# A change to a kernel

A Trainium2 kernel in Tile for eight cores. Each change is traced through the code before it is run; then its result is given, and at the end why.

## The inputs

From the reference program:

~~~python
kernel_name = 'mk_xattn_ffn_d2_seqx_r4_4dfbb6'
~~~

The reference program's inputs, by name, type and shape, before any split over the cores:

~~~text
x: bfloat16 [4, 512, 512]
ctx_2048: bfloat16 [4, 512, 512]
L0_xattn_Wi: bfloat16 [1536, 16]
L0_xattn_bi: bfloat16 [16]
L0_xattn_Wf: bfloat16 [1536, 16]
L0_xattn_bf: bfloat16 [16]
L0_xattn_ln_scale: bfloat16 [512]
L0_ffn_router_w: bfloat16 [16, 512]
L0_ffn_e_bias: bfloat16 [16]
L0_ffn_gate_up_proj: bfloat16 [16, 384, 512]
L0_ffn_down_proj: bfloat16 [16, 512, 192]
L0_ffn_shared_gate_w: bfloat16 [192, 512]
L0_ffn_shared_up_w: bfloat16 [192, 512]
L0_ffn_shared_down_w: bfloat16 [512, 192]
L1_ffn_w_gate: bfloat16 [2048, 512]
L1_ffn_w_up: bfloat16 [2048, 512]
L1_ffn_w_down: bfloat16 [512, 2048]
~~~

## The kernel

This version passes the check below.

~~~python
import math
import ml_dtypes
import numpy as np
from concourse import bass, mybir
from concourse.replica_groups import get_cc_xor_peer_info
BF = mybir.dt.bfloat16
F32 = mybir.dt.float32
FH = mybir.dt.float16
ACT = mybir.ActivationFunctionType
OP = mybir.AluOpType
AX = mybir.AxisListType
ALL8 = [list(range(8))]
BATCH = ("core_a", "core_b")
EIGHT = ("core_a", "core_b", "hbm")
BIG = 1.0e30
QS = 1.0 / math.sqrt(32.0)
LQS = math.log(QS)
def input_shard_spec():
    return {
        "x": (BATCH, None, None),
        "ctx_2048": (BATCH, None, None),
        "L0_ffn_gate_up_proj": (EIGHT, None, None),
        "L0_ffn_down_proj": (EIGHT, None, None),
        "L1_ffn_w_gate": (EIGHT, None),
        "L1_ffn_w_up": (EIGHT, None),
        "L1_ffn_w_down": (None, EIGHT),
    }
ORDER = (
    "warm st0 st1 rs0 nm0 rs1 tx0 ex0.S st2 nm1 tc0 tc1 ec0.S f0 tx1 tc2 tc3 st3 rs2 rs3 nm2 ec1.S nm3 "
    "ex1.V f1 tx2 tx3 ec2.S ec3.V ex2.V ex3.V g0 ls0 mn0 g1 cn0 ls1 fc0 mn1 av0 pu0 f2 f3 f4 f5 ce0.S cn1 "
    "fc1 mc0 av1 ce1.S amg mc1 pd0 f6 f7 f8 f9 f10 epd0.S am1 qb am2 nR am3 E1 am4 E2 E3 E4 qk00 f11 dx00 "
    "et0 epu0.V bc0 ev0 ks0 ks1 qs0 ks2 qs1 qs2 da00 qk01 dx01 cm00 cn2 da01 qk02 dx02 cm01 ce2.S da02 "
    "qk03 dx03 fm cm02 cn3 da03 ce3.S qt0 eq0.S sp00 sp01 sm00 sm01 cm03 E5 qk10 dx10 et1 da10 ev1 dx11 "
    "cb0 qk11 da11 sq0 cm10 dx12 qk12 cm11 da12 dx13 qt1 eq1.S cm12 qk13 da13 sp10 sp11 sm10 sm11 qt2 "
    "eq2.S cm13 cb1 vr0 rv0 sq1 xm0 xg0 xv0 vr1 F0 F1 rv1 pu1 pws pd1 epd1.S pwd xm1 xg1 xv1 ews.S F2 F3 "
    "F4 F5 F6 F7 F8 F9 F10 F11 F12 ys1 ys0 yr1 yr0 yh1 yh0 ewd.S tbl ty1 F13 ty0 ey1.V ey0.V epu1.S bc1 "
    "yf0 yl0 pws1 ews1.V pwd1 ewd1.V yf1 yl1 F14 F15 "
).split()
def kernel(tc, ins, outs):
    nc = tc.nc
    V, S, G, T, Y = nc.vector, nc.scalar, nc.gpsimd, nc.tensor, nc.sync
    out = outs[0]
    cst = np.zeros((128, 128 + 128 + 132 + 16 + 16), np.float32)
    cst[:, 0:128] = np.eye(128)
    t_i, s_i = np.meshgrid(np.arange(128), np.arange(128), indexing="ij")
    cst[:, 128:256] = np.where(t_i <= s_i, 0.0, -BIG)
    ctr = np.eye(128, dtype=np.float32)
    for j in range(4):
        cst[32 * j:32 * j + 32, 256 + 33 * j:256 + 33 * j + 33] = 1.0
        ctr[32 * j:32 * j + 32, 32 * j:32 * j + 32] -= 1.0 / 32
    for j in range(3):
        cst[32 * j:32 * j + 16, 388:404] = np.eye(16)
    cst[:, 404:420] = -cst[:, 388:404]
    cst_d = nc.inline_tensor(cst.astype(ml_dtypes.bfloat16), name="cst_bf")
    csh_d = nc.inline_tensor(np.concatenate([np.eye(128, dtype=np.float32), ctr], 1).astype(np.float16), name="cst_fh")
    id_d = nc.inline_tensor(np.eye(16, dtype=np.float32), name="id_f")
    flag_d = nc.inline_tensor(np.array([[-BIG] * 16, [0.0] * 16], np.float32), name="flag_f")
    import contextlib
    es = contextlib.ExitStack()
    with es:
        P = es.enter_context(tc.sbuf_pool(name="main", bufs=1))
        W2 = es.enter_context(tc.sbuf_pool(name="work", bufs=2))
        W3 = es.enter_context(tc.sbuf_pool(name="work3", bufs=3))
        PT = es.enter_context(tc.psum_pool(name="pt", bufs=2))
        PM = es.enter_context(tc.psum_pool(name="pm", bufs=4))
        PA = es.enter_context(tc.psum_pool(name="pa", bufs=1))
        l0 = contextlib.ExitStack()
        P0 = l0.enter_context(tc.sbuf_pool(name="l0", bufs=1))
        def ps_t(shape, dt=BF):
            return PT.tile(shape, dt, name="pst", tag="pst")
        def ps_m(shape):
            return PM.tile(shape, F32, name="psm", tag="psm")
        S.preload_act_table_set("natural_log_exp_and_others")
        h = Y.partition_id() % 2
        own = bass.ds(h * 256, 256)
        oth = bass.ds((1 - h) * 256, 256)
        xs = P.tile([128, 4, 512], BF, name="xs")
        cx = P.tile([128, 4, 512], BF, name="cx")
        cb = P.tile([128, 420], BF, name="cb")
        ch = P0.tile([128, 256], FH, name="ch")
        idf = P0.tile([16, 16], F32, name="idf")
        flag = P0.tile([16, 1], F32, name="flag")
        def rows2(t):
            return t.rearrange("(b p) e -> p b e", p=128)
        wn = P0.tile([128, 12, 2, 16], BF, name="wn")
        bif = P0.tile([48, 1], BF, name="bif")
        Y.dma_start(out=xs[:, 0:2, :], in_=rows2(ins["x"][0, oth, :]))
        S.dma_start(out=ch[:], in_=csh_d[:])
        Y.dma_start(out=xs[:, 2:4, :], in_=rows2(ins["x"][0, own, :]))
        S.dma_start(out=cb[:], in_=cst_d[:])
        Y.dma_start(out=cx[:, 0:2, :], in_=rows2(ins["ctx_2048"][0, oth, :]))
        S.dma_start(out=wn[:, :, 0, :], in_=ins["L0_xattn_Wi"][:, :].rearrange("(k p) n -> p k n", p=128))
        Y.dma_start(out=cx[:, 2:4, :], in_=rows2(ins["ctx_2048"][0, own, :]))
        S.dma_start(out=wn[:, :, 1, :], in_=ins["L0_xattn_Wf"][:, :].rearrange("(k p) n -> p k n", p=128))
        G.dma_start(out=bif[0:16, :], in_=ins["L0_xattn_bi"][:].rearrange("(n o) -> n o", o=1))
        G.dma_start(out=bif[32:48, :], in_=ins["L0_xattn_bf"][:].rearrange("(n o) -> n o", o=1))
        G.dma_start(out=idf[:], in_=id_d[:])
        Y.dma_start(out=flag[:], in_=flag_d[bass.ds(h, 1), :].rearrange("o e -> e o"))
        ident = cb[:, 0:128]
        maskneg = cb[:, 128:256]
        bdm = cb[:, 256:388]
        selp = cb[:, 388:404]
        seln = cb[:, 404:420]
        identh = ch[:, 0:128]
        ctr_h = ch[:, 128:256]
        gn = P.tile([128, 3, 2, 512], BF, name="gn")
        gu = ins["L0_ffn_gate_up_proj"]
        def gsl(e, lo, n):
            return gu[e, :, :].rearrange("(two i) h -> i two h", two=2)[lo:lo + n, :, :]
        Y.dma_start(out=gn[:, 0, :, :], in_=gsl(0, 0, 128))
        dn = P.tile([128, 4, 2, 192], BF, name="dn")
        for e in range(2):
            Y.dma_start(out=dn[:, :, e, :], in_=rows2(ins["L0_ffn_down_proj"][e, :, :]))
        Y.dma_start(out=gn[0:64, 1, :, :], in_=gsl(0, 128, 64))
        Y.dma_start(out=gn[64:128, 1, :, :], in_=gsl(1, 0, 64))
        Y.dma_start(out=gn[:, 2, :, :], in_=gsl(1, 64, 128))
        lns = P.tile([128, 512], BF, name="lns")
        Y.dma_start(out=lns[:], in_=ins["L0_xattn_ln_scale"][:].partition_broadcast(128))
        rw_n = P.tile([16, 512], BF, name="rw_n")
        Y.dma_start(out=rw_n[:], in_=ins["L0_ffn_router_w"][:, :])
        eb = P.tile([128, 16], BF, name="eb")
        Y.dma_start(out=eb[:], in_=ins["L0_ffn_e_bias"][:].partition_broadcast(128))
        sg_n = P.tile([128, 2, 2, 512], BF, name="sg_n")
        for i, nm in enumerate(("L0_ffn_shared_gate_w", "L0_ffn_shared_up_w")):
            Y.dma_start(out=sg_n[:, 0, i, :], in_=ins[nm][0:128, :])
            Y.dma_start(out=sg_n[0:64, 1, i, :], in_=ins[nm][128:192, :])
        sd_n = P.tile([128, 4, 192], BF, name="sd_n")
        Y.dma_start(out=sd_n[:], in_=rows2(ins["L0_ffn_shared_down_w"][:, :]))
        fg_n = P.tile([128, 2, 2, 512], BF, name="fg_n")
        Y.dma_start(out=fg_n[:, :, 0, :], in_=rows2(ins["L1_ffn_w_gate"][:, :]))
        Y.dma_start(out=fg_n[:, :, 1, :], in_=rows2(ins["L1_ffn_w_up"][:, :]))
        fd_n = P.tile([128, 4, 256], BF, name="fd_n")
        Y.dma_start(out=fd_n[:], in_=rows2(ins["L1_ffn_w_down"][:, :]))
        nhalf = P.tile([128, 1], F32, name="nhalf")
        G.memset(nhalf[:], -0.5)
        eps6 = P.tile([128, 1], F32, name="eps6")
        G.memset(eps6[:], 1e-6)
        one = P.tile([128, 1], FH, name="one")
        G.memset(one[:], 1.0)
        eps5 = P.tile([128, 1], F32, name="eps5")
        G.memset(eps5[:], 1e-5)
        AM3 = P0.tile([128, 2, 256], BF, name="AM3")
        G.memset(AM3[:], 0.0)
        wg = P0.tile([128, 8, 48], FH, name="wg")
        G.memset(wg[:], 0.0)
        vaug = P0.tile([128, 4, 16, 33], FH, name="vaug")
        G.memset(vaug[:, :, :, 32:33], 1.0)
        bff = P0.tile([48, 1], F32, name="bff")
        bff2 = P0.tile([16, 1], F32, name="bff2")
        G.tensor_copy(bff[0:16, :], bif[0:16, :])
        G.tensor_copy(bff[32:48, :], bif[32:48, :])
        G.tensor_add(bff2[:], bff[0:16, :], flag[:])
        for i in range(2):
            o = 32 * i
            G.tensor_add(wg[:, 4:8, o:o + 16], wn[:, 4:8, i, :], wn[:, 8:12, i, :])
        for i in range(2):
            o = 32 * i
            G.tensor_copy(wg[:, 0:4, o:o + 16], wn[:, 0:4, i, :])
        def ln_stats(src, eps=1e-5):
            st = W2.tile([128, 6], F32, name="st", bufs=4)
            mv = W2.tile([128, 2], F32, name="mv", bufs=4)
            V.bn_stats(st[:], src)
            V.bn_aggr(mv[:], st[:])
            rs = W2.tile([128, 1], F32, name="rs", bufs=4)
            V.tensor_scalar(mv[:, 1:2], mv[:, 1:2], eps, None, OP.add)
            G.tensor_tensor(rs[:], mv[:, 1:2], nhalf[:], OP.pow)
            return mv[:, 0:1], rs[:, 0:1]
        xn = P0.tile([128, 4, 512], FH, name="xn")
        xnT = P0.tile([128, 4, 512], FH, name="xnT")
        cxT = P.tile([128, 4, 512], FH, name="cxT")
        def cp(eng, dst, src):
            (V.tensor_copy if eng is V else S.copy)(dst, src)
        def trp(src, dt=FH, pool=None, p=None):
            p = p or PM.tile([128, 4, 128], dt, name="psm", tag="psm") if pool else ps_t([128, 4, 128], dt)
            for k in range(4):
                T.transpose(p[:, k, :], src[:, k * 128:k * 128 + 128], identh if dt == FH else ident)
            return p
        def tr4(dst, src, dt=FH, ev=None):
            cp(ev, dst, trp(src, dt)[:])
        def hd(t):
            return t.rearrange("p (h d) -> p h d", d=32)
        def blk(t, b):
            return t[:, :, b * 128:b * 128 + 128]
        mst = {}
        def stats(b):
            st = W2.tile([128, 6], F32, name="st", bufs=4)
            mv = W2.tile([128, 2], F32, name="mv", bufs=4)
            V.bn_stats(st[:], xs[:, b, :])
            V.bn_aggr(mv[:], st[:])
            mst[b] = mv
        def rstd(b):
            rs = W2.tile([128, 1], F32, name="rs", bufs=4)
            S.activation(rs[:], mst[b][:, 1:2], ACT.Ln, bias=eps5[:, 0:1])
            S.activation(rs[:], rs[:], ACT.Exp, scale=-0.5)
            mst[b] = (mst[b], rs)
        def norm(b):
            mv, rs = mst[b]
            V.tensor_scalar(xn[:, b, :], xs[:, b, :], mv[:, 0:1], rs[:, 0:1], OP.subtract, OP.mult)
        gps = [None, None]
        def gates(hf):
            cs = slice(256 * hf, 256 * hf + 256)
            gps[hf] = ps_m([48, 256])
            for n, k in enumerate((4, 5, 6, 7, 0, 1, 2, 3)):
                src = xnT if k < 4 else cxT
                T.matmul(gps[hf][:], lhsT=wg[:, k, :], rhs=src[:, k % 4, cs],
                         start=(n == 0), stop=(n == 7))
        la = P0.tile([48, 512], F32, name="la")
        lm = P0.tile([48, 512], F32, name="lm")
        Fc = P0.tile([16, 512], F32, name="Fc")
        av = P0.tile([16, 512], F32, name="av")
        Mx = P0.tile([16, 512], F32, name="Mx")
        def lsig(hf):
            cs = slice(256 * hf, 256 * hf + 256)
            S.activation(la[32:48, cs], gps[hf][32:48, :], ACT.Abs, bias=bff[32:48, :])
            S.activation(la[32:48, cs], la[32:48, cs], ACT.Exp, scale=-1.0)
            S.activation(la[32:48, cs], la[32:48, cs], ACT.Ln, bias=1.0)
        def minf(hf):
            cs = slice(256 * hf, 256 * hf + 256)
            V.tensor_scalar(lm[32:48, cs], gps[hf][32:48, :], bff[32:48, :], 0.0, OP.add, OP.min)
        def fcum(hf):
            cs = slice(256 * hf, 256 * hf + 256)
            V.tensor_tensor_scan(Fc[:, cs], lm[32:48, cs], la[32:48, cs], Fc[:, 255:256] if hf else 0.0,
                                 OP.add, OP.subtract)
        def avals(hf):
            cs = slice(256 * hf, 256 * hf + 256)
            V.scalar_tensor_tensor(av[:, cs], gps[hf][0:16, :], (bff[0:16, :] if hf else bff2[0:16, :]), Fc[:, cs],
                                   OP.add, OP.subtract)
        def mcum(hf):
            cs = slice(256 * hf, 256 * hf + 256)
            V.tensor_tensor_scan(Mx[:, cs], av[:, cs], av[:, cs], Mx[:, 255:256] if hf else -3.0e38,
                                 OP.max, OP.max)
        def center(b, vp=None):
            vp = vp or ps_t([128, 512], F32)
            for k in range(4):
                T.matmul(vp[:, k * 128:k * 128 + 128], lhsT=cxT[:, k, b * 128:b * 128 + 128], rhs=ctr_h,
                         start=True, stop=True)
            return vp
        def center_ev(b, vp, ev):
            cp(ev, vaug[:, b, :, 0:32], hd(vp[:]))
        def tr_g(gsrc, usrc, n=128, p=None):
            p = p or ps_t([128, 8, 128])
            for k in range(4):
                T.transpose(p[:, k, 0:n], gsrc[:, k * 128:k * 128 + 128], ident[0:n, 0:n])
            for k in range(4):
                T.transpose(p[:, 4 + k, 0:n], usrc[:, k * 128:k * 128 + 128], ident[0:n, 0:n])
            return p
        def tr_d(dsrc, n=128, p2=None):
            p2 = p2 or ps_t([128, 4, 128])
            for k in range(4):
                T.transpose(p2[0:n, k, :], dsrc[:, k, :], ident)
            return p2
        def tr_unit(dst, gsrc, usrc, dsrc, n=128, ev=None):
            ev = ev or (S, V)
            p = tr_g(gsrc, usrc, n)
            cp(ev[0], dst[:, 0:8, 0:n], p[:, :, 0:n])
            p2 = tr_d(dsrc, n)
            cp(ev[1], dst[0:n, 8:12, :], p2[0:n, :, :])
        NU = 5
        wt = [W3.tile([128, 12, 128], BF, name=f"wt{u}", tag="wt") for u in range(NU)]
        wa = [P.tile([128, 8, 1536], BF, name=f"wa{u}") for u in range(3)]
        dflat = dn[:].rearrange("p b e i -> p b (e i)")
        def usrcs(u):
            if u < 3:
                return gn[:, u, 0, :], gn[:, u, 1, :], dflat[:, :, u * 128:u * 128 + 128]
            j = u - 3
            return fg_n[:, j, 0, :], fg_n[:, j, 1, :], fd_n[:, :, j * 128:j * 128 + 128]
        def bcast(cc, sem, u):
            inc = cc.remote_dma_broadcast_einops(
                wa[u][:], wt[u][:].rearrange("p a b -> p (a b)"), remote_sem=sem, repeat="R p f -> S p R f")
            cc.wait_inc(sem, inc, acquire=[wa[u][:]])
        def send(cc, sem, u, ev=None):
            g, up, d = usrcs(u)
            tr_unit(wt[u], g, up, d, ev=ev)
            bcast(cc, sem, u)
        nR = P0.tile([16, 2], F32, name="nR")
        qb = P0.tile([16, 2], F32, name="qb")
        E = P0.tile([16, 8, 128], F32, name="E")
        Ef = E[:].rearrange("n a b -> n (a b)")
        fm = P0.tile([16, 256], F32, name="fm")
        tmp = P0.tile([48, 2, 256], F32, name="tmp")
        ET = P0.tile([128, 8, 16], F32, name="ET")
        kw = P0.tile([128, 3, 16, 32], FH, name="kw")
        qs = P0.tile([128, 3, 16, 32], FH, name="qs")
        qsT = P0.tile([128, 3, 4, 128], FH, name="qsT")
        Sm = P0.tile([128, 2, 4, 132], FH, name="Sm")
        x1 = P.tile([128, 2, 512], F32, name="x1")
        CT = P0.tile([128, 2, 4, 4, 128], FH, name="CT")
        def et(lo, hi):
            etp = ps_t([128, hi - lo, 16], F32)
            for k in range(lo, hi):
                T.transpose(etp[:, k - lo, :], E[:, k, :], idf[:])
            return etp
        def et_ev(lo, hi, etp):
            V.tensor_copy(ET[:, lo:hi, :], etp[:])
        def eb3(k):
            return ET[:, k, :].unsqueeze(2).to_broadcast([128, 16, 32])
        def kscale(k, eng):
            eng.tensor_tensor(kw[:, k], hd(cx[:, k, :]), eb3(k), OP.mult)
        def qscale(j, eng):
            eng.tensor_tensor(qs[:, j], hd(xn[:, 2 + (j > 0), :]), eb3(3 + j), OP.mult)
        def state_mm(j, ks, hf):
            sps = ps_t([128, 2, 132], F32)
            for kk in range(2):
                kb = 2 * hf + kk
                for k in ks:
                    T.matmul(
                        sps[:, kk, :],
                        lhsT=kw[:, k, 4 * kb:4 * kb + 4, :].rearrange("p h d -> p (h d)"),
                        rhs=vaug[:, k, 4 * kb:4 * kb + 4, :].rearrange("p h d -> p (h d)"),
                        start=(k == ks[0]), stop=(k == ks[-1]))
            return sps
        def state_ev(j, hf, sps):
            V.tensor_tensor(Sm[:, j, 2 * hf:2 * hf + 2, :], sps[:],
                            bdm.unsqueeze(1).to_broadcast([128, 2, 132]), OP.mult)
        def dexp(b, i):
            tk = slice(b * 128, b * 128 + 128)
            dps = ps_m([128, 4, 128])
            T.matmul(dps[:], lhsT=ident, rhs=maskneg.unsqueeze(1).to_broadcast([128, 4, 128]),
                     start=True, stop=False)
            T.matmul(dps[:], lhsT=AM3[:, 0, tk],
                     rhs=selp.rearrange("p (j i) -> p i j", i=4)[:, i, :].unsqueeze(2).to_broadcast([128, 4, 128]),
                     start=False, stop=False)
            for j in range(4):
                hh = 4 * j + i
                T.matmul(dps[:, j, :], lhsT=seln[:, hh:hh + 1].to_broadcast([128, 128]), rhs=AM3[:, 1, tk],
                         start=False, stop=(j == 3))
            return dps
        def dact(dps):
            Dt = W3.tile([128, 4, 128], FH, name="Dt")
            S.activation(Dt[:], dps[:], ACT.Exp)
            return Dt
        def qkmm(b, i):
            ok = slice(256 + b * 128, 256 + b * 128 + 128)
            qk = ps_m([128, 4, 128])
            rows = slice(32 * i, 32 * i + 32)
            for j in range(4):
                T.matmul(qk[:, j, :], lhsT=cxT[rows, j, ok], rhs=xnT[rows, j, ok], start=True, stop=True)
            return qk
        def cmul(b, i, qk, Dt):
            V.scalar_tensor_tensor(CT[:, b, i], qk[:], QS, Dt[:], OP.mult, OP.mult)
        def combine(b):
            if b == 0:
                hps = [PA.tile([128, 8, 33], F32, name=f"acc{hf}", tag=f"acc{hf}") for hf in range(2)]
            else:
                hps = [ps_m([128, 8, 33]) for _ in range(2)]
            for kb in range(4):
                hq = hps[kb // 2][:, 4 * (kb % 2):4 * (kb % 2) + 4, :]
                T.matmul(hq, lhsT=qsT[:, b, kb, :], rhs=Sm[:, 0, kb, :], start=(kb % 2 == 0), stop=False)
                if b == 1:
                    T.matmul(hq, lhsT=qsT[:, 2, kb, :], rhs=Sm[:, 1, kb, :], start=False, stop=False)
            for i in range(4):
                for kb in range(4):
                    hh = 4 * kb + i
                    T.matmul(hps[hh // 8][:, hh % 8, :], lhsT=CT[:, b, i, kb, :], rhs=vaug[:, 2 + b, hh, :],
                             start=False, stop=(i == 3 and kb % 2 == 1))
            return hps
        dens = [W2.tile([128, 16], F32, name="den") for _ in range(2)]
        vars_ = [W2.tile([128, 16], F32, name="var") for _ in range(2)]
        sqs = [W2.tile([128, 16, 32], F32, name="sq", bufs=1)] * 2
        def fin_sq(b, hps):
            for hf in range(2):
                hs = slice(8 * hf, 8 * hf + 8)
                S.activation(sqs[b][:, hs, :], hps[hf][:, :, 0:32], ACT.Square)
                S.activation(dens[b][:, hs], hps[hf][:, :, 32], ACT.Abs)
        def fin_var(b):
            den, var = dens[b], vars_[b]
            for hf in range(2):
                hs = slice(8 * hf, 8 * hf + 8)
                V.tensor_reduce(var[:, hs], sqs[b][:, hs, :], AX.X, OP.add)
            V.scalar_tensor_tensor(den[:], den[:], 1e-6, ET[:, 6 + b, :], OP.add, OP.max)
            V.scalar_tensor_tensor(den[:], den[:], 1e-6, den[:], OP.mult, OP.mult)
            V.scalar_tensor_tensor(var[:], var[:], 1.0 / 32, den[:], OP.mult, OP.add)
        def fin_rs(b):
            var = vars_[b]
            S.activation(var[:], var[:], ACT.Ln)
            S.activation(var[:], var[:], ACT.Exp, scale=-0.5)
        def fin_xm(b, hps):
            for hf in (1, 0):
                hs = slice(8 * hf, 8 * hf + 8)
                V.tensor_tensor(hd(x1[:, b, :])[:, hs, :], hps[hf][:, :, 0:32],
                                vars_[b][:, hs].unsqueeze(2).to_broadcast([128, 8, 32]), OP.mult)
        def fin_xa(b, eng, c):
            if c.start < c.stop:
                eng.tensor_tensor(x1[:, b, c], x1[:, b, c], lns[:, c], OP.mult)
                eng.tensor_tensor(x1[:, b, c], x1[:, b, c], xs[:, 2 + b, c], OP.add)
        y1T = P.tile([128, 4, 256], BF, name="y1T")
        y1lT = P.tile([128, 4, 256], BF, name="y1lT")
        yls = [W2.tile([128, 512], BF, name="yl") for _ in range(2)]
        yhs = [W2.tile([128, 512], BF, name="yh") for _ in range(2)]
        ysc = {}
        def y_bn(b):
            st = W2.tile([128, 6], F32, name="st", bufs=4)
            mv = W2.tile([128, 2], F32, name="mv", bufs=4)
            V.bn_stats(st[:], x1[:, b, :])
            V.bn_aggr(mv[:], st[:])
            ysc[b] = mv
        def y_rs(b):
            rs = W2.tile([128, 1], F32, name="rs", bufs=4)
            S.activation(rs[:], ysc[b][:, 1:2], ACT.Ln, bias=eps5[:, 0:1])
            S.activation(rs[:], rs[:], ACT.Exp, scale=-0.5)
            ysc[b] = (ysc[b][:, 0:1], rs[:, 0:1])
        def y_hi(b):
            V.tensor_scalar(yhs[b][:], x1[:, b, :], ysc[b][0], ysc[b][1], OP.subtract, OP.mult)
        yfs = {}
        def y_f(b, eng):
            yfs[b] = W2.tile([128, 512], F32, name="yf")
            eng.tensor_scalar(yfs[b][:], x1[:, b, :], ysc[b][0], ysc[b][1], OP.subtract, OP.mult)
        def y_lo(b, eng):
            eng.tensor_sub(yls[b][:], yfs[b][:], yhs[b][:])
        ws = P.tile([128, 2, 12, 128], BF, name="ws")
        rwT = P.tile([128, 4, 16], BF, name="rwT")
        ca = contextlib.ExitStack()
        cca = ca.enter_context(tc.collective(replica_groups=ALL8, shared_outs=[wa[u][:] for u in range(3)], sems=3))
        EN = mybir.EngineType
        ms = contextlib.ExitStack()
        ms.enter_context(tc.manual_schedule(engines={EN.PE, EN.Activation, EN.DVE}))
        fz = P0.tile([128, 512], BF, name="fz")
        V.memset(fz[:], 0.0)
        wup = PA.tile([128, 512], F32, name="acc0", tag="acc0")
        def fill(n, w=512):
            for _ in range(n):
                T.matmul(wup[:, 0:w], lhsT=fz[:, 0:128], rhs=fz[:, 0:w], start=True, stop=True)
        def fill2(n, w=512):
            wf = ps_t([128, 512], F32)
            for _ in range(n):
                T.matmul(wf[:, 0:w], lhsT=fz[:, 0:128], rhs=fz[:, 0:w], start=True, stop=True)
        def fill3(n, w=512):
            wf = ps_m([128, 512])
            for _ in range(n):
                T.matmul(wf[:, 0:w], lhsT=fz[:, 0:128], rhs=fz[:, 0:w], start=True, stop=True)
        d = {}
        steps = {}
        def step(name, fn, *deps):
            steps[name] = (fn, deps)
        def put(k, fn):
            def run():
                d[k] = fn()
            return run
        def bank(i):
            return PA.tile([128, 512], F32, name=f"acc{i}", tag=f"acc{i}")
        def bank8(i):
            return PA.tile([128, 8, 128], BF, name=f"acc{i}", tag=f"acc{i}")
        EV = {"S": S, "V": V}
        def ev(name, dst, key, deps, sub=lambda p: p[:]):
            for e in "SV":
                step(f"{name}.{e}", lambda e=e: cp(EV[e], dst(), sub(d[key])), *deps)
        step("warm", lambda: fill(13))
        for b in range(4):
            step(f"st{b}", lambda b=b: stats(b))
            step(f"rs{b}", lambda b=b: rstd(b), f"st{b}")
            step(f"nm{b}", lambda b=b: norm(b), f"rs{b}")
            step(f"tx{b}", put(f"px{b}", lambda b=b: trp(xn[:, b, :], pool=PM)), f"nm{b}")
            ev(f"ex{b}", lambda b=b: blk(xnT, b), f"px{b}", [f"tx{b}"])
            step(f"tc{b}", put(f"pc{b}", lambda b=b: trp(cx[:, b, :], BF, p=None if b < 3 else PA.tile([128, 4, 128], BF, name="acc1", tag="acc1"))))
            ev(f"ec{b}", lambda b=b: blk(cxT, b), f"pc{b}", [f"tc{b}"])
            step(f"cn{b}", put(f"vp{b}", lambda b=b: center(b, bank(b - 2) if b > 1 else None)), f"ec{b}")
            ev(f"ce{b}", lambda b=b: vaug[:, b, :, 0:32], f"vp{b}", [f"cn{b}"], lambda p: hd(p[:]))
        for f in range(2):
            step(f"g{f}", lambda f=f: gates(f), *[f"{x}{b}" for b in (2 * f, 2 * f + 1) for x in ("ex", "ec")])
            step(f"ls{f}", lambda f=f: lsig(f), f"g{f}")
            step(f"mn{f}", lambda f=f: minf(f), f"g{f}")
            step(f"fc{f}", lambda f=f: fcum(f), f"ls{f}", f"mn{f}", *([f"fc0"] if f else []))
            step(f"av{f}", lambda f=f: avals(f), f"fc{f}")
            step(f"mc{f}", lambda f=f: mcum(f), f"av{f}", *([f"mc0"] if f else []))
        for u in range(2):
            g, up, dd = usrcs(u)
            step(f"pu{u}", put(f"pu{u}", lambda g=g, up=up, u=u: tr_g(g, up, p=bank8(1 - u))))
            ev(f"epu{u}", lambda u=u: wt[u][:, 0:8, :], f"pu{u}", [f"pu{u}"])
            step(f"pd{u}", put(f"pd{u}", lambda dd=dd: tr_d(dd)))
            ev(f"epd{u}", lambda u=u: wt[u][:, 8:12, :], f"pd{u}", [f"pd{u}"])
            step(f"bc{u}", lambda u=u: bcast(cca, cca.sems[u], u), f"epu{u}", f"epd{u}")
        def am_g():
            G.tensor_copy(AM3[0:16, 0, :], av[:, 256:512])
            G.tensor_sub(tmp[32:48, 0], av[:, 256:512], AM3[0:16, 0, :])
            G.tensor_copy(AM3[32:48, 0, :], tmp[32:48, 0])
            G.tensor_sub(AM3[64:80, 0, :], tmp[32:48, 0], AM3[32:48, 0, :])
        Mr = Mx[:].rearrange("n (a b) -> n a b", b=128)[:, 1:3, 127]
        step("amg", am_g, "av1")
        step("am1", lambda: V.tensor_copy(AM3[0:16, 1, :], Mx[:, 256:512]), "mc1")
        step("am2", lambda: V.tensor_sub(tmp[32:48, 1], Mx[:, 256:512], AM3[0:16, 1, :]), "am1")
        step("am3", lambda: V.tensor_copy(AM3[32:48, 1, :], tmp[32:48, 1]), "am2")
        step("am4", lambda: V.tensor_sub(AM3[64:80, 1, :], tmp[32:48, 1], AM3[32:48, 1, :]), "am3")
        step("qb", lambda: V.tensor_scalar(qb[:], Mr, LQS, None, OP.add), "mc1")
        step("nR", lambda: V.tensor_scalar(nR[:], Mr, -1.0, None, OP.mult), "mc1")
        step("E1", lambda: S.activation(Ef[:, 384:640], Mx[:, 256:512], ACT.Exp, bias=qb[:, 0:1], scale=-1.0), "qb")
        step("E2", lambda: S.activation(Ef[:, 0:256], av[:, 0:256], ACT.Exp, bias=nR[:, 0:1]), "nR")
        step("E3", lambda: S.activation(Ef[:, 256:384], av[:, 256:384], ACT.Exp, bias=nR[:, 1:2]), "nR")
        step("E4", lambda: S.activation(Ef[:, 640:768], Mx[:, 384:512], ACT.Exp, bias=qb[:, 1:2], scale=-1.0), "qb")
        step("fm", lambda: V.tensor_add(fm[:], Fc[:, 256:512], Mx[:, 256:512]), "mc1")
        step("E5", lambda: S.activation(Ef[:, 768:1024], fm[:], ACT.Exp, scale=-1.0), "fm")
        step("et0", put("et0", lambda: et(0, 6)), "E1", "E2", "E3", "E4")
        step("ev0", lambda: et_ev(0, 6, d["et0"]), "et0")
        def ev1():
            et_ev(6, 8, d["et1"])
            V.tensor_scalar(ET[:, 6:8, :], ET[:, 6:8, :], 1e-6, None, OP.add)
        step("et1", put("et1", lambda: et(6, 8)), "E5")
        step("ev1", ev1, "et1")
        for k in range(3):
            step(f"ks{k}", lambda k=k: kscale(k, G), "ev0")
            step(f"qs{k}", lambda k=k: qscale(k, G), "ev0", "nm2", "nm3")
            step(f"qt{k}", put(f"qt{k}", lambda k=k: trp(qs[:, k].rearrange("p h d -> p (h d)"), FH)), f"qs{k}")
            ev(f"eq{k}", lambda k=k: qsT[:, k], f"qt{k}", [f"qt{k}"])
        for b in range(2):
            for i in range(4):
                step(f"qk{b}{i}", put(f"qk{b}{i}", lambda b=b, i=i: qkmm(b, i)), f"ec{2 + b}", f"ex{2 + b}")
                step(f"dx{b}{i}", put(f"dx{b}{i}", lambda b=b, i=i: dexp(b, i)), "amg", "am4")
                step(f"da{b}{i}", put(f"da{b}{i}", lambda b=b, i=i: dact(d[f"dx{b}{i}"])), f"dx{b}{i}")
                step(f"cm{b}{i}", lambda b=b, i=i: cmul(b, i, d[f"qk{b}{i}"], d[f"da{b}{i}"]), f"qk{b}{i}", f"da{b}{i}")
            kk = ("ks0", "ks1", "ce0", "ce1") if b == 0 else ("ks2", "ce2")
            for hf in range(2):
                step(f"sp{b}{hf}", put(f"sp{b}{hf}", lambda b=b, hf=hf: state_mm(b, (0, 1) if b == 0 else (2,), hf)), *kk)
                step(f"sm{b}{hf}", lambda b=b, hf=hf: state_ev(b, hf, d[f"sp{b}{hf}"]), f"sp{b}{hf}")
            step(f"cb{b}", put(f"h{b}", lambda b=b: combine(b)), f"ce{2 + b}", "sm00", "sm01",
                 *[f"cm{b}{i}" for i in range(4)], *(("eq0",) if b == 0 else ("eq1", "eq2", "sm10", "sm11")))
            step(f"sq{b}", lambda b=b: fin_sq(b, d[f"h{b}"]), f"cb{b}", *(("vr0",) if b else ()))
            step(f"vr{b}", lambda b=b: fin_var(b), f"sq{b}", "ev1")
            step(f"rv{b}", lambda b=b: fin_rs(b), f"vr{b}")
            step(f"xm{b}", lambda b=b: fin_xm(b, d[f"h{b}"]), f"rv{b}")
            step(f"xg{b}", lambda b=b: fin_xa(b, G, slice(288 * b, 512)), f"xm{b}")
            step(f"xv{b}", lambda b=b: fin_xa(b, V, slice(0, 288 * b)), f"xm{b}")
            step(f"ys{b}", lambda b=b: y_bn(b), f"xg{b}", f"xv{b}")
            step(f"yr{b}", lambda b=b: y_rs(b), f"ys{b}")
            step(f"yh{b}", lambda b=b: y_hi(b), f"yr{b}")
            step(f"ty{b}", put(f"ty{b}", lambda b=b: trp(yhs[b][:], BF)), f"yh{b}")
            ev(f"ey{b}", lambda b=b: blk(y1T, b), f"ty{b}", [f"ty{b}"])
            step(f"yf{b}", lambda b=b: y_f(b, V if b else G), f"yr{b}")
            step(f"yl{b}", lambda b=b: y_lo(b, V if b else G), f"yf{b}", f"yh{b}")
        step("pws", put("pws", lambda: tr_g(sg_n[:, 0, 0, :], sg_n[:, 0, 1, :], p=bank8(1))))
        ev("ews", lambda: ws[:, 0, 0:8, :], "pws", ["pws"])
        step("pwd", put("pwd", lambda: tr_d(sd_n[:, :, 0:128])))
        ev("ewd", lambda: ws[:, 0, 8:12, :], "pwd", ["pwd"])
        step("pws1", put("pws1", lambda: tr_g(sg_n[0:64, 1, 0, :], sg_n[0:64, 1, 1, :], n=64)))
        ev("ews1", lambda: ws[:, 1, 0:8, 0:64], "pws1", ["pws1"], lambda p: p[:, :, 0:64])
        step("pwd1", put("pwd1", lambda: tr_d(sd_n[:, :, 128:192], n=64)))
        ev("ewd1", lambda: ws[0:64, 1, 8:12, :], "pwd1", ["pwd1"], lambda p: p[0:64, :, :])
        step("tbl", lambda: S.preload_act_table_set("silu_and_others"), "yr0", "yr1", "rv0", "rv1")
        for i in range(24):
            step(f"F{i}", lambda: fill3(1))
        for i in range(12):
            step(f"f{i}", lambda: fill(1))
        for name in ORDER:
            steps[name][0]()
        ms.close()
        l0.close()
        P1 = es.enter_context(tc.sbuf_pool(name="late", bufs=1, reuse_waits="tile"))
        wa.append(P1.tile([128, 8, 1536], BF, name="wa3"))
        wa.append(wa[0])
        cw = P.tile([128, 2, 16], BF, name="cw")
        NPE = 6
        cwT = P.tile([16, 256], BF, name="cwT")
        c0 = P1.tile([128, 8 - NPE, 256], BF, name="c0")
        c1 = P1.tile([128, 8, 256], BF, name="c1")
        c2 = P1.tile([128, 8, 256], BF, name="c2")
        cd = tc.dram_tile([2, 8, 256], BF, name="cd")
        def route():
            lg = ps_m([128, 2, 16])
            for b in range(2):
                tr4(blk(y1lT, b), yls[b][:], BF, S)
                for q in range(2):
                    src = y1T if q == 0 else y1lT
                    for k in range(4):
                        T.matmul(lg[:, b, :], lhsT=src[:, k, b * 128:b * 128 + 128], rhs=rwT[:, k, :],
                                 start=(q == 0 and k == 0), stop=(q == 1 and k == 3))
            sc = W2.tile([128, 2, 16], F32, name="sc")
            S.activation(sc[:], lg[:], ACT.Tanh, scale=0.5)
            V.tensor_scalar(sc[:], sc[:], 0.5, 0.5, OP.mult, OP.add)
            sb = W2.tile([128, 2, 16], F32, name="sb")
            V.tensor_tensor(sb[:], sc[:], eb[:].unsqueeze(1).to_broadcast([128, 2, 16]), OP.add)
            t8 = W2.tile([128, 2, 8], F32, name="t8")
            wm = W2.tile([128, 2, 16], F32, name="wm")
            for b in range(2):
                V.max(t8[:, b, :], sb[:, b, :])
            for b in range(2):
                V.scalar_tensor_tensor(wm[:, b, :], sb[:, b, :], t8[:, b, 3:4], sc[:, b, :], OP.is_ge, OP.mult)
            sm = W2.tile([128, 2], F32, name="sm")
            V.tensor_reduce(sm[:], wm[:], AX.X, OP.add)
            V.tensor_scalar(sm[:], sm[:], 1e-20, None, OP.add)
            V.reciprocal(sm[:], sm[:])
            V.tensor_tensor(cw[:], wm[:], sm[:].unsqueeze(2).to_broadcast([128, 2, 16]), OP.mult)
        def route_bcast():
            pc = ps_t([16, 2, 128])
            for b in range(2):
                T.transpose(pc[:, b, :], cw[:, b, :], ident)
            V.tensor_copy(cwT[:], pc[:].rearrange("e b t -> e (b t)"))
            Y.dma_start(out=cd[:, :, :].rearrange("o r t -> r o t"), in_=cwT[:])
            Y.dma_start(out=c0[:], in_=cd[0, NPE:8, :].partition_broadcast(128))
            Y.dma_start(out=c1[0:64], in_=cd[0].partition_broadcast(64))
            Y.dma_start(out=c1[64:128], in_=cd[1].partition_broadcast(64))
            Y.dma_start(out=c2[:], in_=cd[1].partition_broadcast(128))
        hst = P1.tile([128, 18, 256], BF, name="hst")
        Qp = P1.tile([128, 2, 512], BF, name="Qp")
        Qo = P1.tile([128, 2, 512], BF, name="Qo")
        x2 = P1.tile([128, 2, 512], F32, name="x2")
        x3 = P1.tile([128, 2, 512], F32, name="x3")
        w2f = wa[2][:].rearrange("p r f -> p (r f)")
        th = w2f[:, 0:2048].rearrange("p (n m) -> p n m", n=4)
        xh = w2f[:, 2048:3072].rearrange("p (b e) -> p b e", b=2)
        xl = w2f[:, 3072:4096].rearrange("p (b e) -> p b e", b=2)
        y3T = y1T
        yo = Qo
        vs = P.tile([128, 2], F32, name="vs")
        cxh = P1.tile([128, 4, 256], FH, name="cxh")
        ya = wa[1][:].rearrange("p r f -> p (r f)")[:, 0:8192]
        yav = [ya[:, lo:lo + 8 * n].rearrange("p (r e) -> p r e", r=8) for lo, n in ((0, 512), (4096, 256), (6144, 256))]
        BOTH = slice(0, 256)
        TS = (slice(0, 128), slice(128, 256))
        def gate_up(yT, wl, hT, c_of=None, n=128, ts=BOTH):
            w = ts.stop - ts.start
            gp = ps_m([128, 2, w])
            for g in range(2):
                for k in range(4):
                    T.matmul(gp[0:n, g, :], lhsT=wl(4 * g + k), rhs=yT[:, k, ts], start=(k == 0), stop=(k == 3))
            sl = W3.tile([128, w], BF, name="sl")
            S.activation(sl[0:n, :], gp[0:n, 0, :], ACT.Silu)
            if c_of is not None:
                cp = c_of()
                s2 = W3.tile([128, 256], BF, name="s2")
                V.tensor_tensor(s2[:], sl[:], cp, OP.mult)
                sl = s2
            V.tensor_tensor(hT[0:n, ts], sl[0:n, :], gp[0:n, 1, :], OP.mult)
        def down(acc, hT, b, wd, first, last, n=128):
            T.matmul(acc[:], lhsT=hT[0:n, b * 128:b * 128 + 128], rhs=wd, start=first, stop=last)
        def acc_pair():
            return [PA.tile([128, 512], F32, name=f"acc{b}", tag=f"acc{b}") for b in range(2)]
        acc = acc_pair()
        units = []
        for j, n in ((0, 128), (1, 64)):
            units.append((lambda k, j=j, n=n: ws[:, j, k, 0:n], None,
                          ws[0:n, j, 8:12, :].rearrange("p a b -> p (a b)"), n))
        for u in range(3):
            for r in range(8):
                def c_of(u=u, r=r):
                    if u == 0 and r < NPE:
                        pc = PT.tile([128, 256], F32, name="cpp", tag="pst")
                        for b in range(2):
                            T.matmul(pc[:, b * 128:b * 128 + 128], lhsT=cw[:, b, 2 * r:2 * r + 1].to_broadcast([128, 128]),
                                     rhs=ident, start=True, stop=True)
                        return pc[:]
                    return c0[:, r - NPE, :] if u == 0 else (c1 if u == 1 else c2)[:, r, :]
                units.append((lambda k, u=u, r=r: wa[u][:, r, k * 128:k * 128 + 128], c_of,
                              wa[u][:, r, 1024:1536], 128))
        cz = contextlib.ExitStack()
        def gather(u):
            with tc.collective(replica_groups=ALL8, shared_outs=[wa[u][:]], sems=1) as cc:
                send(cc, cc.sems[0], u, (V, V))
        NT = len(units)
        LAG = 11
        late = []
        def slot(idx):
            return hst[:, 16 + idx if idx < 2 else idx % 16, :]
        def moe_down(idx):
            _, _, wd, n = units[idx]
            hT = slot(idx)
            down(acc[0], hT, 0, wd, idx == 0, idx == NT - 1, n)
            if 2 <= idx < NT - LAG:
                down(acc[1], hT, 1, wd, idx == 2, False, n)
            else:
                late.append((hT, wd, n))
        def prep():
            pr = ps_t([128, 4, 16])
            for k in range(4):
                T.transpose(pr[:, k, :], rw_n[:, k * 128:k * 128 + 128], ident[0:16, 0:16])
            V.tensor_copy(rwT[:], pr[:])
        cc = None
        for idx, (wl, c_of, wd, n) in enumerate(units):
            if idx == 1:
                route()
            if idx == 3:
                route_bcast()
                send(cca, cca.sems[2], 2, (S, V))
                ca.close()
            if idx == 8:
                gather(3)
                G.tensor_scalar(cxh[:], cxT[:, :, 256:512], 0.5, None, OP.mult)
            if idx == NT - 4:
                es2 = es.enter_context(tc.manual_schedule(engines={EN.PE, EN.Activation, EN.DVE}))
            gate_up(y1T, wl, slot(idx), c_of, n)
            if idx == 0:
                prep()
            if idx:
                moe_down(idx - 1)
            if idx == 19:
                cc = cz.enter_context(tc.collective(replica_groups=ALL8, shared_outs=[wa[4][:], Qp[:], ya], sems=6))
                send(cc, cc.sems[0], 4, (V, V))
                vps = PT.tile([128, 2], F32, name="vps", tag="pst")
                for b in range(2):
                    for nb in range(4):
                        T.matmul(vps[:, b:b + 1], lhsT=cxh[:, nb, b * 128:b * 128 + 128], rhs=one[:],
                                 start=(nb == 0), stop=(nb == 3))
                V.tensor_copy(vs[:], vps[:])
        zf = y1lT[:].rearrange("p a b -> p (a b)")
        def warm(n, dst, w=512):
            for _ in range(n):
                T.matmul(dst[:, 0:w], lhsT=zf[:, 0:128], rhs=zf[:, 0:w], start=True, stop=True)
        def x2q(t):
            V.tensor_tensor(x2[:, t, :], acc[t][:], x1[:, t, :], OP.add)
            m, r = ln_stats(x2[:, t, :])
            V.tensor_scalar(Qo[:, t, :], x2[:, t, :], m, r, OP.subtract, OP.mult)
        def x2s(t):
            V.tensor_scalar(xh[:, t, :], x2[:, t, :], vs[:, t:t + 1], None, OP.add)
            V.scalar_tensor_tensor(xl[:, t, :], x2[:, t, :], vs[:, t:t + 1], xh[:, t, :], OP.add, OP.subtract)
        def qsend(t):
            for arm in tc.SwitchCoreId([EN.Pool], n=128):
                peer = get_cc_xor_peer_info(arm.logical, 1, node_id_4=arm.node_id_4)
                cc.remote_dma(Qp[:, t, :], Qo[:, t, :], remote_sem=cc.sems[1 + t], local_sem=None,
                              pid=peer.peer_pid, routing_id=peer.peer_routing_id,
                              dma_engine_mask=peer.peer_dma_mask)
            cc.wait_inc(cc.sems[1 + t], 16, acquire=[Qp[:, t, :]])
        NL = 4
        for hT, wd, n in late[:NL]:
            down(acc[1], hT, 1, wd, False, False, n)
        moe_down(NT - 1)
        x2q(0)
        for i, (hT, wd, n) in enumerate(late[NL:]):
            down(acc[1], hT, 1, wd, False, i == len(late) - NL - 1, n)
        qsend(0)
        x2q(1)
        x2s(0)
        sps = [ps_m([128, 512]) for _ in range(4)]
        def score(nb, t, own, first, last):
            T.matmul(sps[nb][:], lhsT=(Qo if own else Qp)[:, t, nb * 128:nb * 128 + 128],
                     rhs=cx[:, (2 if own else 0) + t, :], start=first, stop=last)
        fw = ps_t([128, 512], F32)
        warm(2, fw)
        for nb in range(4):
            score(nb, 0, True, True, False)
        warm(2, fw)
        qsend(1)
        x2s(1)
        for nb in range(4):
            score(nb, 0, False, False, False)
        for nb in range(4):
            score(nb, 1, True, False, False)
        acc = acc_pair()
        def xadd(b):
            for n, src in enumerate((xh, xl)):
                T.matmul(acc[b][:], lhsT=ident, rhs=src[:, b, :], start=(n == 0), stop=False)
        for nb in range(4):
            score(nb, 1, False, False, True)
            S.activation(th[:, nb, :], sps[nb][:], ACT.Tanh, scale=0.5 / math.sqrt(512.0))
        y3s = {}
        mr = {}
        def y3st(b):
            mr[b] = ln_stats(acc[b][:])
        def y3n(b):
            y3s[b] = W2.tile([128, 512], BF, name="yh")
            V.tensor_scalar(y3s[b][:], x3[:, b, :], mr[b][0], mr[b][1], OP.subtract, OP.mult)
        for b in range(2):
            xadd(b)
            for nb in range(4):
                T.matmul(acc[b][:], lhsT=cxh[:, nb, b * 128:b * 128 + 128], rhs=th[:, nb, :],
                         start=False, stop=(nb == 3))
            if b == 0:
                y3st(0)
            S.copy(x3[:, b, :], acc[b][:])
        fw = ps_m([128, 512])
        warm(6, fw)
        y3n(0)
        y3st(1)
        y3n(1)
        def y3tr(b):
            p = trp(y3s[b][:], BF)
            for q in (slice(0, 2), slice(2, 4)):
                cp(S, y3T[:, q, TS[b]], p[:, q, :])
        def fw_l(u):
            return lambda k: wa[3 + u // 8][:, u % 8, k * 128:k * 128 + 128]
        def fdw(u, lo, hi):
            return wa[3 + u // 8][:, u % 8, 1024 + lo:1024 + hi]
        accF = acc_pair()
        accH = PM.tile([128, 256], F32, name="psm", tag="psm")
        def ffn_t0(u):
            down(accF[0], hst[:, u, :], 0, fdw(u, 0, 512), u == 0, u == 15)
        def ffn_t1(u, a, c):
            T.matmul(a, lhsT=hst[:, u, 128:256], rhs=fdw(u, c.start, c.stop), start=(u == 0), stop=(u == 15))
        PC = ((0, slice(0, 512)), (1, slice(0, 256)), (1, slice(256, 512)))
        accP = (accF[0][:], accF[1][:, 0:256], accH[:])
        def y_out(k):
            t, c = PC[k]
            V.tensor_tensor(yo[:, t, c], accP[k], x3[:, t, c], OP.add)
        y3tr(0)
        for u in range(16):
            gate_up(y3T, fw_l(u), hst[:, u, :], ts=TS[0])
            if u == 3:
                y3tr(1)
            if u > 1:
                ffn_t0(u - 2)
        for u in range(16):
            gate_up(y3T, fw_l(u), hst[:, u, :], ts=TS[1])
            if u < 2:
                ffn_t0(14 + u)
            else:
                ffn_t1(u - 2, accP[1], PC[1][1])
            if u == 2:
                y_out(0)
        ffn_t1(14, accP[1], PC[1][1])
        for u in range(2):
            ffn_t1(u, accP[2], PC[2][1])
        ffn_t1(15, accP[1], PC[1][1])
        for u in range(2, 16):
            ffn_t1(u, accP[2], PC[2][1])
        y_out(1)
        y_out(2)
        for arm in tc.SwitchCoreId([EN.Pool], n=128):
            me = arm.logical % 8
            for k, (t, c) in enumerate(PC):
                if me:
                    peer = get_cc_xor_peer_info(arm.logical, me, node_id_4=arm.node_id_4)
                    cc.remote_dma(yav[k][:, me], yo[:, t, c], remote_sem=cc.sems[3 + k], local_sem=None,
                                  pid=peer.peer_pid, routing_id=peer.peer_routing_id,
                                  dma_engine_mask=peer.peer_dma_mask)
                else:
                    n = sum(bin(get_cc_xor_peer_info(arm.logical + q, q, node_id_4=arm.node_id_4).peer_dma_mask).count("1")
                            for q in range(1, 8))
                    cc.wait_inc(cc.sems[3 + k], n, acquire=[yav[k]])
        orow = out.rearrange("b (h t p) e -> p (b h) t e", h=2, t=2)
        for arm in tc.SwitchCoreId([EN.SP], n=128):
            if arm.logical % 8 == 0:
                for k, (t, c) in enumerate(PC):
                    Y.dma_start(out=orow[:, 0, t, c], in_=yo[:, t, c])
                    Y.dma_start(out=orow[:, 1:8, t, c], in_=yav[k][:, 1:8])
        cz.close()
~~~

## The check

Each version is built for the chip and then run in the instruction-level simulator with its race detector on. The run must end, and the outputs must be finite and agree with the reference within bounds. A version can fail by a data race, a semaphore race, a deadlock, NaN or inf, wrong values, a read of memory that it has not written, or a refusal by the build. The simulator fills memory that was never written with NaN and refuses most reads of bytes that still belong to an earlier tile. Tile gives a tile its slot at its first write; tiles of one tag take their slots in the order in which the code first writes them, while other ready work may be reordered; a deadlock over slots is found when the kernel is built.

## Change 1, to the kernel above

~~~diff
--- before.py
+++ after.py
@@ -162,8 +162,7 @@
             V.bn_stats(st[:], src)
             V.bn_aggr(mv[:], st[:])
             rs = W2.tile([128, 1], F32, name="rs", bufs=4)
-            V.tensor_scalar(mv[:, 1:2], mv[:, 1:2], eps, None, OP.add)
-            G.tensor_tensor(rs[:], mv[:, 1:2], nhalf[:], OP.pow)
+            G.scalar_tensor_tensor(rs[:], mv[:, 1:2], eps, nhalf[:], OP.add, OP.pow)
             return mv[:, 0:1], rs[:, 0:1]
         xn = P0.tile([128, 4, 512], FH, name="xn")
         xnT = P0.tile([128, 4, 512], FH, name="xnT")
@@ -413,7 +412,7 @@
         cca = ca.enter_context(tc.collective(replica_groups=ALL8, shared_outs=[wa[u][:] for u in range(3)], sems=3))
         EN = mybir.EngineType
         ms = contextlib.ExitStack()
-        ms.enter_context(tc.manual_schedule(engines={EN.PE, EN.Activation, EN.DVE}))
+        ms.enter_context(tc.manual_schedule(engines={EN.PE, EN.Activation, EN.DVE, EN.Pool}))
         fz = P0.tile([128, 512], BF, name="fz")
         V.memset(fz[:], 0.0)
         wup = PA.tile([128, 512], F32, name="acc0", tag="acc0")
~~~

### Trace

1. Hunks. The first, in `ln_stats`, drops `V.tensor_scalar(mv[:, 1:2], mv[:, 1:2], eps, None, OP.add)` and folds it with the Pool `pow` into `G.scalar_tensor_tensor(rs[:], mv[:, 1:2], eps, nhalf[:], OP.add, OP.pow)`. It touches the `mv`, `rs` and `nhalf` tiles, all fp32 in SBUF. The second adds `EN.Pool` to the `tc.manual_schedule` around the `ORDER` loop, ended by `ms.close()`. No shape, bank, tag or semaphore count changes.

2. Does the fused form compute the same value? The kernel's own use fixes the operand order: `avals` computes `(gps + bff) - Fc` from `scalar_tensor_tensor(out, in0, scalar, in1, OP.add, OP.subtract)`. So the new line gives `(var + eps) ** nhalf`, with `G.memset(nhalf[:], -0.5)`. That is 1/sqrt(var + eps), eps 1e-5 by default. With var >= 0 the base is at least 1e-5, so no NaN arises. The value matches.

3. Does any reader need `mv[:, 1:2]` with eps already added? `ln_stats` returns `mv[:, 0:1], rs[:, 0:1]`; its callers `x2q` and `y3st` use only those. `stats` and `y_bn` build their own `mv` and add eps through the `eps5` bias. Nothing reads the lost update.

4. Operands on Pool: `rs`, `mv`, `nhalf` come from W2, W2 and P, all SBUF, each [128,1] at partition 0. The Trainium skill forbids Pool any PSUM operand; `y3st(b)` passes `acc[b][:]`, but only `V.bn_stats` reads it. `pow` with a tensor exponent already ran on Pool. Whether this builder offers `scalar_tensor_tensor` on Pool is not shown by another printed line; the Trainium skill does not say. This stays a residual refusal risk.

5. Ordering of the fused op. `V.bn_aggr` writes `mv`, Pool reads column 1, and V then uses `rs` in `Qo[:, t, :]` or `y3s[b]`. All are tile accesses, so Tile derives the V-to-Pool and Pool-to-V waits. The removed V op carried only its own dependency; no manual wait goes with it. `mv` and `rs` have `bufs=4`. After four from `stats` and two from `y_bn`, `x2q` takes two and `y3st` two; earlier holders finish in `norm`, `y_hi` and `yf`, all traced earlier. No slot cycle.

6. Pool order under hunk two, from `ORDER`: `amg`, `bc0`, `ks0 ks1 qs0 ks2 qs1 qs2`, `xg0`, `xg1`, `bc1`, `yf0 yl0` (`yf1 yl1` go to V). First trip: `amg` needs `av1`, hence `g1` and `wg`. The Pool writers of `wg` are traced before the block and depend on loads alone. `av1` stands before `amg` in the list, so no back edge.

7. Can a blocking `cc.wait_inc` in `bc0` hang the cores? Taking it as blocking Pool, its send needs `epd0.S` and `epu0.V`, both listed before it. Their producers are `pd0` and `pu0`, fed by weights. On every core the only manual Pool work ahead is `amg`, which needs no peer data. All eight therefore send, and all waits for `sems[0]` are met. `ks0` starts later, which costs time only.

8. Middle: `sp00` needs `ks0`, `ks1`; `cb0` needs `eq0` after `qs0`. These PE and Activation steps stand after the Pool steps they need. `xg0` needs `xm0`, listed before. `bc1` needs `epu1.S` and `epd1.S`, listed before, and `xg1` before it needs only local results plus the completed `bc0`. So every core reaches the `bc1` send and its wait on `sems[1]` is met.

9. Last: `yf0` follows `bc1`; it needs `yr0`, earlier. `yl0` needs `yh0`, earlier. `yf` has two slots in W2 for two tiles, and `yls` are distinct tiles. No third `yf` is requested. The last V steps `yf1 yl1` do not need Pool. Slots close.

10. Pool after Pool: `am_g` writes `tmp[32:48, 0]` from partitions 0-15, then reads it at 32-47 for the copy, and again into 64-79. The Trainium skill warns that consecutive Pool instructions are no barrier between Q7 cores. Manual order alone would not close that, but Tile still generates all semaphores from tile accesses; the edges on `tmp` and `AM3` remain. The `xg` chain stays on the same partitions.

11. How the builder handles a collective's Pool instructions inside a manual block is not in the printed lines. The collective itself is entered before `ms`, so its ready signals are traced ahead of the ordered steps.

12. Weighing: no race, value change or wait cycle follows. The riskiest new access is Pool's read of `mv[:, 1:2]` after `V.bn_aggr(mv[:], st[:])`, closed by the tile dependency on `mv`. The forecast is a pass, with a build refusal of the Pool operation as the main remaining risk.

Verdict before the run: it passes the check (chance of passing: 66 in 100).

### Result

The version was refused by the build.

~~~text
ValueError: I-1387: Engine Pool is invalid for TensorScalarPtr instruction. Must be DVE. A scalar_tensor_tensor runs only on the Vector engine (DVE), and the compiler refuses the program. Use nc.vector.scalar_tensor_tensor
~~~

## Trying a fix

Step 4 left this refusal open: I-1387 rejects the added `G.scalar_tensor_tensor` in `ln_stats`, since that operation runs only on DVE; all other uses are `V`. The repair keeps both calculations on Pool, as `tensor_scalar` and `tensor_tensor`, forms Pool already runs here; moving `pow` to DVE is unshown.

~~~diff
--- before.py
+++ after.py
@@ -163,5 +163,6 @@
             V.bn_aggr(mv[:], st[:])
             rs = W2.tile([128, 1], F32, name="rs", bufs=4)
-            G.scalar_tensor_tensor(rs[:], mv[:, 1:2], eps, nhalf[:], OP.add, OP.pow)
+            G.tensor_scalar(rs[:], mv[:, 1:2], eps, None, OP.add)
+            G.tensor_tensor(rs[:], rs[:], nhalf[:], OP.pow)
             return mv[:, 0:1], rs[:, 0:1]
         xn = P0.tile([128, 4, 512], FH, name="xn")
~~~

Pool already runs `tensor_scalar` with an immediate for `cxh` and ran the tensor `pow` before the change. The in-place step on `rs` stays on the same partitions and Tile orders it, with no new tile or slot. The refusal may have hidden a fault of `EN.Pool` in `tc.manual_schedule`: the collective's Pool work now follows the `ORDER` list. Its producers all stand earlier, so a pass is likelier than not. Chance of passing: 77 in 100.

The patched version passed the check.

The run confirms that the refused operation was the only obstacle the check met; the patched version was not run on a chip. The patch cures the fault for the check: the eps addition and `pow` stay on Pool, in two legal instructions. It gives up the single fused instruction. The `EN.Pool` hunk passed together with this split. The printed code shows no other place to mend.

## Why change 1 failed

The instruction decides the case, not its arithmetic: `scalar_tensor_tensor` belongs to the Vector engine alone, whatever its operands and whatever ALU operations it carries. The rule comes from the build's message. Before the change, `ln_stats` kept within it because Vector added eps through `tensor_scalar`, and Pool received a plain `tensor_tensor` with `pow`.

On a chip. The build refuses this version, so no program exists and nothing reaches a chip.

The trace in hindsight. Step 4 reached the right place and left it open: it called the operation on Pool "a residual refusal risk", and step 12 named it as the main remaining risk but still forecast a pass. The unchecked assumption was that a legal Pool `pow` through `tensor_tensor` carries over to the fused form. The printed code gave a hint: `avals`, `cmul`, `fin_var`, `x2s` and `route` all issue `scalar_tensor_tensor` on `V`, while Pool gets `tensor_tensor`, `tensor_scalar`, `tensor_sub`, `tensor_add`, copies and memsets. That suggests the rule without proving it. The patched version uses two of those kinds.

Step 7 is also false where it takes `cc.wait_inc` as blocking Pool. By default it executes nothing and holds no engine; later accesses to `wa[u]`, its `acquire` buffer, wait. `bcast` does not ask for a blocking form, so `ks0` is not held behind `bc0` by that wait. Step 8's "completed `bc0`" falls with it. The finding of no wait cycle there is unharmed. Step 9's remark that `yf1 yl1` "do not need Pool" holds only for the engine they run on: `yf1` reads columns 288 to 511 of `x1[:, 1, :]`, which `xg1` writes on Pool. `xg1` is listed earlier, so the order still closes.

To carry over. When a change fuses two instructions or moves one to another engine, check that the new instruction kind itself is allowed on that engine; a `scalar_tensor_tensor` is refused on Pool even where `tensor_tensor` with the same `pow` is accepted.
